# A change to a kernel

A Trainium2 kernel in raw Bass. Each change is traced through the code before it is run; then its result is given, and at the end why.

## The inputs

From the reference program:

~~~python
kernel_name = 'mk_macaron_d1_jaxref_r8_ea3c8a'
_drawn_inputs = setup_inputs
def setup_inputs(seed: int=0):
    np.random.seed(seed)
    _w = jnp.asarray
    def _L0_attn_setup():
        import jax, jax.numpy as jnp
        import numpy as np
        B, S, D_MODEL = (2, 256, 128)
        NUM_HEADS, ATTN_DIM = (16, 64)
        key = jax.random.key(seed)
        ks = jax.random.split(key, 9)
        scale = 1.0 / np.sqrt(D_MODEL)
        states = jax.random.normal(ks[0], (B, S, D_MODEL), dtype=jnp.float32)
        Wq = jax.random.normal(ks[1], (D_MODEL, NUM_HEADS * ATTN_DIM), dtype=jnp.float32) * scale
        bq = jnp.zeros((NUM_HEADS * ATTN_DIM,), dtype=jnp.float32)
        Wk = jax.random.normal(ks[2], (D_MODEL, NUM_HEADS * ATTN_DIM), dtype=jnp.float32) * scale
        bk = jnp.zeros((NUM_HEADS * ATTN_DIM,), dtype=jnp.float32)
        Wv = jax.random.normal(ks[3], (D_MODEL, NUM_HEADS * ATTN_DIM), dtype=jnp.float32) * scale
        bv = jnp.zeros((NUM_HEADS * ATTN_DIM,), dtype=jnp.float32)
        Wo = jax.random.normal(ks[4], (NUM_HEADS * ATTN_DIM, D_MODEL), dtype=jnp.float32) * scale
        bo = jnp.zeros((D_MODEL,), dtype=jnp.float32)
        return {'states': states, 'Wq': Wq, 'bq': bq, 'Wk': Wk, 'bk': bk, 'Wv': Wv, 'bv': bv, 'Wo': Wo, 'bo': bo}
    _L0_attn_in = _L0_attn_setup()
    def _L0_ffn_setup():
        import jax, jax.numpy as jnp
        import numpy as np
        B, S, D = (4, 256, 128)
        E = 8
        DFF = 512
        CAP_FACTOR = 1.25
        key = jax.random.key(seed)
        ks = jax.random.split(key, 4)
        std_gate = float(np.sqrt(0.1 / D))
        inputs = jax.random.normal(ks[0], (B, S, D), dtype=jnp.float32)
        gate_w = jax.random.normal(ks[1], (E, D), dtype=jnp.float32) * std_gate
        w1 = jax.random.normal(ks[2], (E, D, DFF), dtype=jnp.float32) * (1.0 / np.sqrt(D))
        b1 = jnp.zeros((E, DFF), dtype=jnp.float32)
        w2 = jax.random.normal(ks[3], (E, DFF, D), dtype=jnp.float32) * (1.0 / np.sqrt(DFF))
        b2 = jnp.zeros((E, D), dtype=jnp.float32)
        return {'inputs': inputs, 'gate_w': gate_w, 'w1': w1, 'b1': b1, 'w2': w2, 'b2': b2}
    _L0_ffn_in = _L0_ffn_setup()
    _d = {'L0_attn_states': _L0_attn_in['states'], 'L0_attn_Wq': _L0_attn_in['Wq'], 'L0_attn_bq': _L0_attn_in['bq'], 'L0_attn_Wk': _L0_attn_in['Wk'], 'L0_attn_bk': _L0_attn_in['bk'], 'L0_attn_Wv': _L0_attn_in['Wv'], 'L0_attn_bv': _L0_attn_in['bv'], 'L0_attn_Wo': _L0_attn_in['Wo'], 'L0_attn_bo': _L0_attn_in['bo'], 'L0_ffn_gate_w': _L0_ffn_in['gate_w'], 'L0_ffn_w1': _L0_ffn_in['w1'], 'L0_ffn_b1': _L0_ffn_in['b1'], 'L0_ffn_w2': _L0_ffn_in['w2'], 'L0_ffn_b2': _L0_ffn_in['b2']}
    _x0 = _d['L0_attn_states']
    _d['L0_attn_states'] = jax.random.normal(jax.random.fold_in(jax.random.key(seed), 1), (4, 512, 128), dtype=_x0.dtype)
    del _x0
    return _d
def setup_inputs(seed=0):
    import zlib
    import numpy as np
    out = dict(_drawn_inputs(seed))
    spreads = {'L0_attn_bq': (0.0, 0.685),
     'L0_attn_bk': (0.0, 0.8),
     'L0_attn_bv': (0.0, 0.1),
     'L0_attn_bo': (0.0, 0.1),
     'L0_ffn_b1': (0.0, 0.509),
     'L0_ffn_b2': (0.0, 0.385)}
    factors = {}
    for name, (base, spread) in spreads.items():
        noise = np.random.default_rng([zlib.crc32(name.encode()), seed]).standard_normal(out[name].shape)
        drawn = base * np.exp(spread * noise) if base else spread * noise
        out[name] = jnp.asarray(drawn.astype(out[name].dtype))
    for name, factor in factors.items():
        out[name] = (out[name] * factor).astype(out[name].dtype)
    return out
~~~

## The kernel

This version passes the check below. Parts that the changes do not touch are left out, as marked.

~~~python
from contextlib import ExitStack
import numpy as np
import concourse.bass as bass
from concourse import mybir
F32 = mybir.dt.float32
F16 = mybir.dt.float16
BF16 = mybir.dt.bfloat16
U32 = mybir.dt.uint32
# ... lines 9 to 22 stand in the diff
CAP = 320
SLOTS = E * CAP
DFF = 512
FT = DFF // P
NPAIR = 8
HD = 64
# ... lines 29 to 35 stand in the diff
POOL_LOWS = [(0, 0), (0, 1), (2, 0), (2, 1)]
V_LOWS = [(1, 0), (1, 1)]
X_STATS, X_APPLY, X_TURN = {0: 2, 1: 3}, {0: 1, 1: 2, 2: 3}, {1: 1, 2: 2, 3: 3}
B1_COL, BQ_COL, BK_COL, BO_COL, GW_COL, ROWS = 0, 32, 40, 48, 49, 57
class Steps:
    def __init__(self, eng, sem, base, total):
        self.eng, self.sem, self.base, self.total, self.k = eng, sem, base, total, 0
    def done(self, ins):
        self.k += 1
        ins.then_inc(self.sem, 1)
        self.eng.wait_ge(self.sem, self.base + self.k)
    def end(self):
        assert self.k == self.total, (self.k, self.total)
def macaron(nc, x_d, wq, bq, wk, bk, wv, bv, wo, bo, gate_w, w1, b1, w2, b2, out):
    ctx = ExitStack()
    with ctx:
        def sb(name, shape, dt):
            return ctx.enter_context(nc.sbuf_tensor(name, shape, dt))
# ... lines 54 to 57 left out
        disp = [nc.dram_tensor(f"disp{k}", [SLOTS + NTOK, ROW], F32, kind="Internal").ap() for k in range(2)]
        ytok = [nc.dram_tensor(f"ytok{k}", [NTOK + SLOTS, P], F32, kind="Internal").ap() for k in range(2)]
        x_v = x_d.rearrange("b s d -> (b s) d").rearrange("(t p) d -> p t d", p=P)
        out_v = out.rearrange("b s d -> (b s) d").rearrange("(t p) d -> p t d", p=P)
        y_v = [y[0:NTOK, :].rearrange("(t p) d -> p t d", p=P) for y in ytok]
        X = sb("X", [P, NT, P], F32)
        XN = sb("XN", [P, NT, ROW], F32)
# ... lines 65 to 69 left out
        Wf = sb("Wf", [P, 4096], F32)
# ... lines 71 to 74 left out
        b2bc = sb("b2bc", [P, E * P], F32)
        rows = sb("rows", [ROWS, P], F32)
        RT = sb("RT", [P, ROWS], F32)
        empty = sb("empty", [P, SLOTS // P, ROW], F32)
        identf = sb("identf", [P, P], F32)
        identb = sb("identb", [P, P], BF16)
        onesb = sb("onesb", [P, P], BF16)
        lower = sb("lower", [P, P], BF16)
        maskn = sb("maskn", [P, P], BF16)
        pick = sb("pick", [P, E], F32)
        ebase = sb("ebase", [P, E], F32)
        tok = sb("tok", [P, NT], F32)
        number = sb("number", [P, NT], U32)
# ... lines 88 to 93 stand in the diff
        r0 = sb("r0", [P, NT], F32)
        ra = sb("ra", [P, NT], F32)
        rb = sb("rb", [P, NT], F32)
# ... lines 97 to 110 left out
        base = sb("base", [P, NT], F32)
# ... lines 112 to 117 left out
        idx = sb("idx", [P, NT], U32)
        XE = [sb(f"XE{u}", [P, 3, ROW], F32) for u in range(2)]
        nxt = [sb(f"nxt{u}", [P, 3], U32) for u in range(2)]
        who = [sb(f"who{u}", [P, 3], U32) for u in range(2)]
# ... lines 122 to 126 left out
        am = sb("am", [P, 8], F32)
# ... lines 128 to 131 left out
        Pf = [[sb(f"Pf{h}", [P, 1280], F32) for h in range(2)], [Wf[:, 1280 * h:1280 * (h + 1)] for h in range(2)]]
        Tv = [sb("Tv", [P, GN], F32), Wf[:, 2560:2560 + GN]]
# ... lines 134 to 138 left out
        CT = sb("CT", [P, NPAIR, GN], F32)
        yT = sb("yT", [P, GN], F32)
# ... lines 141 to 151 stand in the diff
        S = {n: sem(n) for n in names}
        w1_in, w2_in = [S["w1_in0"], S["w1_in1"]], [S["w2_in0"], S["w2_in1"]]
        xe_in, y_sc = [S["xe_in0"], S["xe_in1"]], [S["y_sc0"], S["y_sc1"]]
        half = lambda h: slice(HD * h, HD * h + HD)
        gsem = [sem(f"gathered{g}") for g in range(NG)]
        x_in = [sem(f"x_in{k}") for k in range(NS)]
# ... lines 158 to 161 left out
        def score_bank(h, c):
            return sc[2 * h + (c == 1)]
        @block.sync
        def _(sp):
            def load_w1(e, u):
                sp.dma_start(W1[u][:], w1[bass.ds(e, 1), :, :].rearrange("a d f -> (a d) f")).then_inc(w1_in[u], 16)
            def load_w2(e, u):
                sp.dma_start(W2[u][:], w2[bass.ds(e, 1), :, :].rearrange("a (t p) d -> p (a t) d", p=P)).then_inc(w2_in[u], 16)
            def load_tokens(e, u, phase):
# ... lines 171 to 192 stand in the diff
                n0 = E * phase
                def first_layer(e, u):
                    sp.wait_ge(S["xe_ready"], n0 + e + 1)
                    load_tokens(e + 2, u, phase)
                    sp.wait_ge(S["h_ps"], FT * (n0 + e + 1))
                    load_w1(e + 2, u)
                def second_layer(e, u):
                    sp.wait_ge(S["y_ps"], n0 + e + 1)
                    load_w2(e + 2, u)
                first_layer(0, 0)
                with sp.Fori(0, E // 2 - 2) as ee:
# ... lines 204 to 210 left out
                for u in range(2):
                    sp.wait_ge(y_sc[u], 48 * (E // 2) * (phase + 1))
                for g in range(NG):
                    sp.dma_start(G[:, GT * g:GT * g + GT, :], y_v[phase][:, GT * g:GT * g + GT, :]).then_inc(gsem[g], 16)
            with sp.Fori(0, NG) as g:
                sp.wait_ge(S["combined"], NG + 1 + g)
                sp.dma_start(out_v[:, bass.ds(GT * g, GT), :], X[:, bass.ds(GT * g, GT), :]).then_inc(S["out_done"], 16)
# ... lines 218 to 246 stand in the diff
                pool.tensor_tensor(r0[:, a], ve[:, a], mhalf[:, a], ALU.pow).then_inc(S["rs_pow"], 1)
            def dispatch(n, phase, k0, tiles):
                pool.wait_ge(S["idx_ready"], n + 1)
                pool.sem_inc(S["passed"], 1)
                for t in range(k0, k0 + tiles):
                    pool.indirect_dma_start(disp[phase], bass.IndirectOffsetOnAxis(ap=idx[:, t:t + 1], axis=0),
                                            XN[:, t, :], None).then_inc(S["scattered"], 16)
            def experts(phase):
                with pool.Fori(0, E // 2) as ee:
                    for u in range(2):
                        pool.wait_ge(S["y_ready"], E * phase + 2 * ee + u + 1)
                        pool.sem_inc(S["passed"], 1)
                        for j in range(3):
# ... lines 260 to 276 stand in the diff
            def v_low(i, u):
                pool.wait_ge(S["v_hi"], i + 1)
# ... lines 279 to 291 left out
            def batch_inv_std(b):
                inv_std(NS + NG + b, 0, GT)
            def batch_dispatch(b):
                dispatch(NS + b, 1, 0, GT)
            inv_std(NS, 0, GT)
            inv_std(NS + 1, 0, GT)
            for r in range(NPAIR):
# ... lines 299 to 305 stand in the diff
                    batch_inv_std(0)
            with pool.Fori(2, NG) as b:
# ... lines 308 to 317 left out
        def _(act):
            act.sem_inc(S["yt"], 1)
            act.sem_inc(S["ct_ready"], 1)
            act.dma_start(rows[B1_COL:B1_COL + 32, :], b1.rearrange("e (t p) -> (e t) p", p=P)).then_inc(S["rows_in"], 16)
            act.dma_start(rows[BQ_COL:BQ_COL + 8, :], bq.rearrange("(r p) -> r p", p=P)).then_inc(S["rows_in"], 16)
# ... lines 323 to 334 stand in the diff
                        for ft in range(FT):
                            k = FT * (2 * ee + u) + ft
                            act.wait_ge(S["h_ps"], FT * E * phase + k + 1)
                            act.activation(hT[u][:, ft, :], hbank[ft][:, 0:CAP], ACT.Relu,
                                           bias=RT[:, bass.ds(B1_COL + k, 1)]).then_inc(S["h_ready"], 1)
            def copy_xt(n, g, ps):
                act.wait_ge(S["xt_ps"], n + 1)
                act.activation(xT[:, GN * g:GN * g + GN], ps[:], ACT.Copy).then_inc(S["xt_ready"], 1)
            def exp_logits(n, k0, tiles):
                act.wait_ge(S["dl_ready"], n + 1)
                act.activation(el[:, k0:k0 + tiles], dl[:, k0:k0 + tiles], ACT.Exp).then_inc(S["el_ready"], 1)
# ... lines 346 to 358 stand in the diff
                act.dma_start(bvf[32 * k:32 * k + 1, :], bv.rearrange("(a n) -> a n", a=1)).then_inc(S["bv_in"], 16)
            experts(0)
            split_x(0)
            unscale = am[:, 5:6]
            def tanh_qk(i, r):
# ... lines 364 to 367 left out
                act.activation(Tq[u][:], pj0[:], ACT.Tanh, bias=RT[:, BQ_COL + r:BQ_COL + r + 1], scale=unscale).then_inc(S["tq"], 1)
                act.wait_ge(S["k_ps"], i + 1)
                act.activation(Tk[u][:], pj1[:], ACT.Tanh, bias=RT[:, BK_COL + r:BK_COL + r + 1], scale=unscale).then_inc(S["tk"], 1)
            def tanh_v(i, u):
# ... lines 372 to 374 left out
                act.activation(Tv[u][:], pj0[:], ACT.Tanh, scale=unscale).then_inc(S["tv"], 1)
# ... lines 376 to 381 left out
            def exps(s, u, c):
                a, n, _ = CHUNKS[c]
                for h in range(2):
# ... lines 385 to 387 left out
                    act.activation(Pf[u][h][:, a:a + n], score_bank(h, c)[:, 0:n], ACT.Exp, scale=0.125,
                                   bias=pshift[:]).then_inc(S["exp_done"], 1)
            def copy_ct(t, r):
                act.wait_ge(S["ct_ps"], t + 1)
                act.activation(CT[:, r, :], tT[:], ACT.Copy).then_inc(S["ct_ready"], 1)
            def out_tanh(b, ps):
                act.wait_ge(S["wo_ps"], b + 1)
                act.activation(yT[:], ps[:], ACT.Tanh, bias=RT[:, BO_COL:BO_COL + 1]).then_inc(S["yt"], 1)
# ... lines 396 to 427 left out
        def _(pe):
            mm = nc.tensor.matmul
# ... lines 430 to 433 left out
            def logits(g, at, ps, done):
                for t in range(GT):
                    o = E * (GT * at + t)
                    last = mm(ps[:, o:o + E], xT[:, P * (GT * g + t):P * (GT * g + t) + P], RT[:, GW_COL:GW_COL + E],
                              start=True, stop=True)
                if done:
                    last.then_inc(S["logit_ps"], 1)
            def rank_tokens(n, k0, tiles, ps):
                pe.wait_ge(S["mask_ready"], n + 1)
                mm(ps[:, 0:tiles * E], lower[:], mask[:, k0:k0 + tiles, :].rearrange("p t e -> p (t e)"), start=True, stop=False)
                for t in range(tiles - 1):
                    mm(ps[:, E * (t + 1):tiles * E].rearrange("p (t e) -> p t e", e=E), onesb[:],
                       mask[:, k0 + t:k0 + t + 1, :].broadcast_to([P, tiles - 1 - t, E]), start=False, stop=t == tiles - 2)
                for t in range(tiles):
                    last = mm(ps[:, tiles * E:(tiles + 1) * E], onesb[:], mask[:, k0 + t, :], start=t == 0, stop=t == tiles - 1)
                last.then_inc(S["rank_ps"], 1)
            def experts(phase):
                def tokens(n, u, cnt):
                    pe.wait_ge(xe_in[u], 32 * (cnt + 1))
                    nc.tensor.transpose(tT[:, 0:P], XE[u][:, 0, 0:P], identf[:])
                    nc.tensor.transpose(tT[:, P:2 * P], XE[u][:, 1, 0:P], identf[:])
                    m = CAP - 2 * P
                    nc.tensor.transpose(tT[:, 2 * P:CAP], XE[u][0:m, 2, 0:P], identf[0:m, 0:m]).then_inc(S["xe_ps"], 1)
                def hidden(n, u, cnt, first=False):
                    pe.wait_ge(w1_in[u], 16 * (cnt + 1))
                    pe.wait_ge(S["xe_ready"], n + 1)
                    for ft in range(FT):
                        if not first:
                            pe.wait_ge(S["h_ready"], FT * (n - 1) + ft + 1)
                        mm(hbank[ft][:, 0:CAP], W1[u][:, P * ft:P * ft + P], xeT[:], start=True, stop=True).then_inc(S["h_ps"], 1)
                def outputs(n, u, cnt):
                    pe.wait_ge(w2_in[u], 16 * (cnt + 1))
                    ybank = (pj0, pj1)[u]
                    for j, m in enumerate((P, P, CAP - 2 * P)):
                        for ft in range(FT):
                            if j == 0:
                                pe.wait_ge(S["h_ready"], FT * n + ft + 1)
                            last = mm(ybank[0:m, P * j:P * j + P], hT[u][:, ft, P * j:P * j + m], W2[u][:, ft, :],
                                      start=ft == 0, stop=ft == FT - 1)
                    last.then_inc(S["y_ps"], 1)
                n0, c0 = E * phase, E // 2 * phase
# ... lines 475 to 482 left out
                        outputs(n, u, c0 + ee)
                hidden(n0 + E - 1, 1, c0 + E // 2 - 1)
# ... lines 485 to 515 stand in the diff
                if g:
                    pe.wait_ge(S["x_lo"], g)
                transpose_group(xa, tT, S["xa_ps"])
# ... lines 519 to 522 left out
            def qk(i, b, r):
# ... lines 524 to 528 left out
                for w, ps, done in ((0, pj0, "q_ps"), (1, pj1, "k_ps")):
                    if w and not first:
                        pe.wait_ge(S["tk"], i)
                    if w and r == 0 and not first:
                        pe.wait_ge(S["rank_read"], NS + b - 1)
                    for t, (wl, xl) in enumerate(TERMS):
                        last = mm(ps[:], wpart(w, wl, r), (XL if xl else XH)[:, bass.ds(GN * b, GN)],
                                  start=t == 0, stop=t == 2)
                    last.then_inc(S[done], 1)
            def v(i, b, r):
                pe.wait_ge(S["tq"], i + 1)
                for t in range(GT):
                    o = pj0[:, P * t:P * t + P]
                    for k, (wl, xl) in enumerate(TERMS):
                        mm(o, (XL if xl else XH)[:, bass.ds(GN * b + P * t, P)], wpart(2, wl, r), start=k == 0, stop=False)
                    last = mm(o, onesb[:], bvs[:, P * r:P * r + P], start=False, stop=True)
                last.then_inc(S["v_ps"], 1)
            def scores(s, u, c, bank_read=None):
# ... lines 547 to 557 left out
                for kt in kts:
                    o, w = KOFF[kt] - a, GN - P * kt
                    for h in range(2):
                        mm(score_bank(h, c)[:, o:o + w], Tk[u][half(h), P * kt:P * kt + P], Tq[u][half(h), P * kt:GN],
# ... lines 562 to 585 left out
            def context_t(t, u):
                pe.wait_ge(S["ctxn"], 2 * t + 2)
                tt_free(t)
                transpose_group(cn[u], tT, S["ct_ps"])
            def project_out(b, ps, first=0, end=NPAIR):
                tt_free(NPAIR * b + end)
                for r in range(first, end):
                    last = mm(ps[:], Wf[:, 3072 + P * r:3072 + P * r + P], CT[:, r, :], start=r == 0, stop=r == NPAIR - 1)
                if end == NPAIR:
                    last.then_inc(S["wo_ps"], 1)
            def turn_out(b):
                pe.wait_ge(S["yt"], b + 2)
                for t in range(GT):
                    last = nc.tensor.transpose(tT[:, P * t:P * t + P], yT[:, P * t:P * t + P], identf[:])
                last.then_inc(S["yt_ps"], 1)
            def turn_batch(b):
                pe.wait_ge(S["xn_ready"], NG + b + 1)
                transpose_group(XN, tT, S["xt_ps"])
            def route_logits(b, ps):
                pe.wait_ge(S["xt_ready"], NG + b + 1)
                logits(0, 0, ps, True)
            def rank_batch(b, ps):
                rank_tokens(NS + b, 0, GT, ps)
            def step(b, r, project=True, score=True, mix=True, turn=True, early=None, late=None, end=None,
# ... lines 610 to 630 left out
                if late:
                    pe.wait_ge(S["tk"], i + 1)
                    late()
                if mix:
                    context(i - 2, u, 1)
                if end:
                    pe.wait_ge(S["exp_done"], 6 * (i - 1) + 3)
# ... lines 638 to 643 stand in the diff
                     tt_read=(S["x_lo"], NG) if r == 3 else None)
            with pe.Fori(1, NG) as b:
                early = {3: lambda: project_out(b - 1, tT), 4: lambda: turn_out(b - 1), 6: lambda: turn_batch(b - 1)}
# ... lines 647 to 649 left out
                late = {7: lambda: rank_batch(b - 1, pj1)}
                end = {6: lambda: route_logits(b - 1, sc[1])}
                c1_read = {7: (S["dl_ready"], NS + b)}
                for r in range(NPAIR):
                    step(b, r, early=early.get(r), late=late.get(r), end=end.get(r),
                         c1_read=c1_read.get(r), tt_read=tt_read.get(r))
            step(NG, 0, project=False)
            pairs = NPAIR * NG
            pe.wait_ge(S["rank_read"], NS + NG - 1)
            project_out(NG - 1, pj1, 0, 6)
# ... lines 660 to 662 left out
            project_out(NG - 1, pj1, 6, 7)
            context_t(pairs - 1, 1)
            project_out(NG - 1, pj1, 7, 8)
# ... lines 666 to 668 left out
            route_logits(NG - 1, sc[1])
            rank_batch(NG - 1, sc[3])
            experts(1)
        @block.vector
        def _(dve):
            cnt = {"ln": 0}
            def ln_stats(n, first_tile, k0, tiles):
                s = Steps(dve, S["stat_step"], 2 * n, 2)
                dve.memset(spare[:], 0.0)
                for t in range(tiles):
                    last = dve.bn_stats(st[:, k0 + t, :], X[:, bass.ds(first_tile + t, 1), :].rearrange("p a d -> p (a d)"))
                s.done(last)
                dve.memset(spare[:], 0.0)
                for t in range(k0, k0 + tiles):
                    last = dve.bn_aggr(mv[:, t, :], st[:, t, :])
                s.done(last)
                a = slice(k0, k0 + tiles)
                dve.tensor_scalar(ve[:, a], mv[:, a, 1], EPS, None, ALU.add).then_inc(S["var_ready"], 1)
                s.end()
            def ln_scale(n, k0, tiles):
                s = Steps(dve, S["scale_step"], 3 * n, 3)
                dve.wait_ge(S["rs_pow"], n + 1)
                a = slice(k0, k0 + tiles)
# ... lines 692 to 694 left out
                s.end()
            def ln_apply(dst, first_tile, k0, tiles, done):
                for t in range(tiles):
                    xt = X[:, bass.ds(first_tile + t, 1), :].rearrange("p a d -> p (a d)")
# ... lines 699 to 705 stand in the diff
                dve.wait_ge(S["logit_ps"], n + 1)
                s.done(dve.tensor_reduce(mx[:, a], lg, X_AXIS, ALU.max))
                dve.tensor_tensor(dl[:, a], lg, wide(mx), ALU.subtract).then_inc(S["dl_ready"], 1)
                dve.wait_ge(S["dl_ready"], n + 1)
                s.done(dve.tensor_scalar(m0[:, a], dl[:, a], 0.0, None, ALU.is_equal))
# ... lines 711 to 717 stand in the diff
                dve.wait_ge(S["mask_ready"], n + 1)
                dve.tensor_tensor(bases[:, a], every(ebase), mask[:, a], ALU.mult)
                dve.wait_ge(S["rank_ps"], n + 1)
                s.done(dve.tensor_tensor(pos[:, a], ps[:, 0:tiles * E].rearrange("p (t e) -> p t e", e=E), every(carry), ALU.add))
                dve.tensor_reduce(base[:, a], bases[:, a], X_AXIS, ALU.add)
                dve.tensor_tensor(carry[:], carry[:], ps[:, tiles * E:(tiles + 1) * E], ALU.add).then_inc(S["rank_read"], 1)
                s.done(dve.tensor_tensor(ranks[:, a], pos[:, a], mask[:, a], ALU.mult))
                s.done(dve.tensor_reduce(rank[:, a], ranks[:, a], X_AXIS, ALU.add))
                dve.tensor_scalar(keep[:, a], rank[:, a], float(CAP), None, ALU.is_le)
                s.done(dve.tensor_tensor(slot[:, a], rank[:, a], base[:, a], ALU.add))
# ... lines 728 to 733 stand in the diff
                s.done(dve.scalar_tensor_tensor(wts[:, tiles_at], pr[:, a], 0.5, keep[:, a], ALU.mult, ALU.mult))
                s.end()
            def experts(phase):
                m = CAP - 2 * P
                def tokens(n, u, cnt):
                    dve.wait_ge(xe_in[u], 32 * (cnt + 1))
                    dve.tensor_copy(nxt[u][:, 0:2], XE[u][:, 0:2, P:ROW].rearrange("p j a -> p (j a)").bitcast(U32))
                    dve.tensor_copy(nxt[u][0:m, 2:3], XE[u][0:m, 2, P:ROW].bitcast(U32))
                    dve.wait_ge(S["xe_ps"], n + 1)
                    dve.tensor_copy(xeT[:], tT[:, 0:CAP]).then_inc(S["xe_ready"], 1)
                def keep_numbers(n, u, cnt):
# ... lines 745 to 748 left out
                    dve.tensor_copy(who[u][0:m, 2:3], nxt[u][0:m, 2:3]).then_inc(S["kept"], 1)
                def outputs(n, e, u):
                    yb = (pj0, pj1)[u]
                    dve.wait_ge(S["y_ps"], n + 1)
                    bias = b2bc[:, bass.ds(P * e, P)]
                    dve.tensor_tensor(Y[u][:, 0:2, :], yb[:, 0:2 * P].rearrange("p (j d) -> p j d", j=2),
                                      bias.unsqueeze(1).broadcast_to([P, 2, P]), ALU.add)
# ... lines 756 to 762 stand in the diff
                                             ALU.subtract).then_inc(S["w_split"], 1)
                n0, c0 = E * phase, E // 2 * phase
                tokens(n0, 0, c0)
                tokens(n0 + 1, 1, c0)
                def pair(ee, last):
                    for u in range(2):
                        e = 2 * ee + u
                        keep_numbers(n0 + e, u, c0 + ee)
                        if not last:
                            dve.wait_ge(S["kept"], n0 + e + 1)
                            tokens(n0 + e + 2, u, c0 + ee + 1)
                        if phase == 0:
# ... lines 775 to 780 left out
            def combine(phase, g):
                dve.wait_ge(gsem[g], 16 * (phase + 1))
                for t in range(GT * g, GT * g + GT):
                    last = dve.scalar_tensor_tensor(X[:, t, :], G[:, t, :], wts[:, t:t + 1], X[:, t, :], ALU.mult, ALU.add)
                last.then_inc(S["combined"], 1)
            dve.memset(carry[:], 0.0).then_inc(S["carry0"], 1)
            def first_stats(k):
                dve.wait_ge(x_in[k], 16)
                ln_stats(k, FIRST[k][0], *FIRST[k])
            def first_apply(k):
                t0, tiles = FIRST[k]
# ... lines 792 to 826 stand in the diff
            s.done(dve.tensor_scalar(am[:, 5:6], am[:, 3:4], 2.0 ** -14, None, ALU.mult))
            s.end()
            dve.wait_ge(S["b2_in"], 16)
            experts(0)
            dve.wait_ge(S["bv_in"], 48)
            dve.wait_ge(S["bvs_zero"], 1)
            s = Steps(dve, S["bv_ready"], 0, 8)
            s.done(dve.tensor_scalar(bvr, bvf[:], am[:, 4:5], None, ALU.mult))
# ... lines 835 to 841 left out
            s.end()
            def x_stats(g):
                combine(0, g)
                dve.wait_ge(S["combined"], g + 1)
                ln_stats(NS + g, GT * g, 0, GT)
            def x_apply(g):
                ln_scale(NS + g, 0, GT)
# ... lines 849 to 851 left out
            def x_low(g):
                dve.wait_ge(S["x_hi"], g + 1)
                dve.tensor_tensor(XL[:, GN * g:GN * g + GN], tT[:], XH[:, GN * g:GN * g + GN], ALU.subtract).then_inc(S["x_lo"], 1)
# ... lines 855 to 871 left out
            def normalise(c, u, h):
                heads = cx[:, 0:GT * (HD + 1)].rearrange("p (t d) -> p t d", d=HD + 1)
# ... lines 874 to 880 left out
            def step(b, r, score=True, mix=True, turn=True, between=None, late=None):
# ... lines 882 to 892 left out
                if late:
                    late()
# ... lines 895 to 897 left out
            def add_out(b):
                dve.wait_ge(S["yt_ps"], b + 1)
                xg = X[:, bass.ds(GT * b, GT), :]
                dve.tensor_tensor(xg, xg, tT[:].rearrange("p (t d) -> p t d", d=P), ALU.add).then_inc(S["x_added"], 1)
                dve.wait_ge(S["x_added"], b + 1)
            def norm_batch(n, g):
                ln_scale(NS + NG - 1 + n, 0, GT)
                dve.wait_ge(S["scattered"], 16 * (NT + GT * g))
                dve.tensor_copy(XN[:, 0:GT, P:ROW].rearrange("p t a -> p (t a)").bitcast(U32), number[:, bass.ds(GT * g, GT)])
# ... lines 907 to 914 left out
                if r in X_STATS:
                    x_stats(X_STATS[r])
# ... lines 917 to 931 stand in the diff
            normalise(NPAIR * NG - 2, 0, 1)
            normalise(NPAIR * NG - 1, 1, 0)
            normalise(NPAIR * NG - 1, 1, 1)
# ... lines 935 to 943 stand in the diff
_INS = ["L0_attn_states", "L0_attn_Wq", "L0_attn_bq", "L0_attn_Wk", "L0_attn_bk", "L0_attn_Wv", "L0_attn_bv",
        "L0_attn_Wo", "L0_attn_bo", "L0_ffn_gate_w", "L0_ffn_w1", "L0_ffn_b1", "L0_ffn_w2", "L0_ffn_b2"]
# ... lines 946 to 958 left out
~~~

## The check

Each version is built for the chip and then run in the instruction-level simulator with its race detector on. The run must end, and the outputs must be finite and agree with the reference within bounds. A version can fail by a data race, a semaphore race, a deadlock, NaN or inf, wrong values, a read of memory that it has not written, or a refusal by the build. The simulator fills memory that was never written with NaN and refuses most reads of bytes that still belong to an earlier tile.

## Change 1, to the kernel above

~~~diff
--- before.py
+++ after.py
@@ -9,14 +9,13 @@
 ALU = mybir.AluOpType
 ACT = mybir.ActivationFunctionType
 X_AXIS = mybir.AxisListType.X
-ABSMAX = bass.bass_isa.ReduceOp.max
 P = 128
 NTOK = 2048
 NT = 16
 GT = 4
 NG = NT // GT
 GN = GT * P
-FIRST = ((0, 4), (4, 4), (8, 8))
+FIRST = tuple((GT * g, GT) for g in range(NG))
 NS = len(FIRST)
 ROW = P + 1
 E = 8
@@ -29,7 +28,8 @@
 EPS = 1e-5
 NEG = -30000.0
 LN_PSHIFT = float(np.log(16.0))
-ROUTE_STEPS = 13
+CHOOSE_STEPS, PLACE_STEPS, WEIGHT_STEPS = 4, 6, 3
+WPART = 3072 // E
 KOFF = [0, 512, 1024, 896]
 CHUNKS = [(0, 512, [0]), (512, 512, [1, 3]), (1024, 256, [2])]
 ORDER = [(c, h) for c in range(3) for h in range(2)]
@@ -88,6 +88,8 @@
         mhalf = sb("mhalf", [P, NT], F32)
         pshift = sb("pshift", [P, 1], F32)
         spare = sb("spare", [P, 1], F32)
+        onesf = sb("onesf", [1, P], F32)
+        amr = sb("amr", [1, 1], F32)
         st = sb("st", [P, NT, 6], F32)
         mv = sb("mv", [P, NT, 2], F32)
         ve = sb("ve", [P, NT], F32)
@@ -141,11 +143,11 @@
         sc = [bank(f"sc{i}") for i in range(4)]
         pj0, pj1, cx, tT = bank("pj0"), bank("pj1"), bank("cx"), bank("tT")
         hbank = sc
-        names = """w_in rows_in b2_in bv_in slots_empty consts bvs_zero bv_zero pool_const rt_ps rt_ready
+        names = """w_in wo_in rows_in b2_in bv_in slots_empty ytok_zero consts bvs_zero bv_zero pool_const rt_ps rt_ready
             carry0 stat_step scale_step var_ready rs_pow xn_ready xa_ready xa_ps xt_ps xt_ready
-            logit_ps dl_ready el_ready mask_ready rank_ps rank_read route_step idx_ready scattered
+            logit_ps dl_ready el_ready mask_ready rank_ps rank_read choose_step place_step weight_step idx_ready scattered
             w1_in0 w1_in1 w2_in0 w2_in1 xe_in0 xe_in1 xe_ps xe_ready h_ps h_ready y_ps y_ready y_sc0 y_sc1
-            kept combined passed amax amax_all wscale bv_ready w_split w_ready
+            kept combined passed amax amax_t amax_row amax_all wscale bv_ready w_split w_ready
             q_ps k_ps v_ps tq tk tv v_hi v_lo
             s_ps exp_done p_hi p_lo_v p_lo_p ctx_ps rden_ready ctxn ct_ps ct_ready wo_ps yt yt_ps x_added
             x_hi x_lo out_done""".split()
@@ -171,22 +173,30 @@
                 d = disp[phase]
                 sp.dma_start(XE[u][:, 0:2, :], d[bass.ds(e * CAP, 2 * P), :].rearrange("(p j) d -> p j d", j=2)).then_inc(xe_in[u], 16)
                 sp.dma_start(XE[u][0:CAP - 2 * P, 2, :], d[bass.ds(e * CAP + 2 * P, CAP - 2 * P), :]).then_inc(xe_in[u], 16)
-            def fill(phase):
+            def fill_slots(phase):
                 sp.dma_start(disp[phase][0:SLOTS, :].rearrange("(p j) d -> p j d", p=P), empty[:]).then_inc(S["slots_empty"], 16)
-                sp.dma_start(ytok[phase][0:NTOK, :].rearrange("(p j) d -> p j d", p=P), empty[:, 0:NT, 0:P]).then_inc(S["slots_empty"], 16)
+            def fill_tokens(phase):
+                sp.dma_start(ytok[phase][0:NTOK, :].rearrange("(p j) d -> p j d", p=P), empty[:, 0:NT, 0:P]).then_inc(S["ytok_zero"], 16)
             for k, (t0, tiles) in enumerate(FIRST):
                 sp.dma_start(X[:, t0:t0 + tiles, :], x_v[:, t0:t0 + tiles, :]).then_inc(x_in[k], 16)
             for phase in range(2):
                 if phase:
                     sp.wait_ge(S["y_ps"], E)
+                    fill_slots(1)
+                    fill_tokens(1)
                 else:
-                    sp.wait_ge(S["consts"], 2)
-                    fill(0)
+                    sp.wait_ge(S["consts"], 1)
+                    fill_slots(0)
+                    for k, w in enumerate((wq, wk, wv)):
+                        sp.dma_start(Wf[:, 1024 * k:1024 * (k + 1)], w).then_inc(S["w_in"], 16)
                 for u in range(2):
                     load_w1(u, u)
                     load_w2(u, u)
-                if phase:
-                    fill(1)
+                if not phase:
+                    fill_tokens(0)
+                    sp.dma_start(b2bc[:], b2.rearrange("e d -> (e d)").partition_broadcast(P)).then_inc(S["b2_in"], 16)
+                    sp.dma_start(Wf[:, 3072:4096].rearrange("p (r d) -> p r d", d=P),
+                                 wo.rearrange("(r p) d -> p r d", p=P)).then_inc(S["wo_in"], 16)
                 sp.wait_ge(S["scattered"], 16 * NT * (phase + 1))
                 load_tokens(0, 0, phase)
                 load_tokens(1, 1, phase)
@@ -218,29 +228,24 @@
             sp.wait_ge(S["out_done"], 16 * NG)
         @block.gpsimd
         def _(pool):
-            pool.memset(mhalf[:], -0.5)
+            pool.memset(empty[:], 0.0).then_inc(S["pool_const"], 1)
             pool.memset(identf[:], 0.0).then_inc(S["pool_const"], 1)
-            pool.memset(identb[:], 0.0).then_inc(S["pool_const"], 1)
-            pool.memset(onesb[:], 1.0).then_inc(S["pool_const"], 1)
-            pool.memset(maskn[:], 0.0).then_inc(S["pool_const"], 1)
+            pool.wait_ge(S["pool_const"], 1)
+            pool.iota(empty[:, :, P:ROW].bitcast(U32), [[1, SLOTS // P], [1, 1]], base=NTOK,
+                      channel_multiplier=SLOTS // P).then_inc(S["consts"], 1)
+            pool.wait_ge(S["pool_const"], 2)
+            pool.affine_select(out=identf[:], in_=identf[:], compare_op=ALU.not_equal, fill=1.0, base=0,
+                               pattern=[[-1, P]], channel_multiplier=1).then_inc(S["consts"], 1)
+            pool.memset(mhalf[:], -0.5).then_inc(S["pool_const"], 1)
             pool.memset(lower[:], 1.0).then_inc(S["pool_const"], 1)
-            pool.wait_ge(S["pool_const"], 5)
-            for m in (identf, identb):
-                pool.affine_select(out=m[:], in_=m[:], compare_op=ALU.not_equal, fill=1.0, base=0,
-                                   pattern=[[-1, P]], channel_multiplier=1)
-            pool.affine_select(out=maskn[:], in_=maskn[:], compare_op=ALU.is_ge, fill=NEG, base=0,
-                               pattern=[[1, P]], channel_multiplier=-1)
+            pool.memset(onesb[:], 1.0)
+            pool.wait_ge(S["pool_const"], 4)
             pool.affine_select(out=lower[:], in_=lower[:], compare_op=ALU.is_ge, fill=0.0, base=0,
                                pattern=[[1, P]], channel_multiplier=-1)
             pool.iota(pick[:], [[-1, E]], base=E, channel_multiplier=0, allow_small_or_imprecise_dtypes=True)
             pool.iota(ebase[:], [[CAP, E]], base=-1, channel_multiplier=0, allow_small_or_imprecise_dtypes=True)
             pool.iota(tok[:], [[P, NT]], base=SLOTS, channel_multiplier=1, allow_small_or_imprecise_dtypes=True)
-            pool.iota(number[:], [[P, NT]], base=0, channel_multiplier=1)
-            pool.memset(pshift[:], LN_PSHIFT).then_inc(S["consts"], 1)
-            pool.memset(empty[:], 0.0).then_inc(S["pool_const"], 1)
-            pool.wait_ge(S["pool_const"], 6)
-            pool.iota(empty[:, :, P:ROW].bitcast(U32), [[1, SLOTS // P], [1, 1]], base=NTOK,
-                      channel_multiplier=SLOTS // P).then_inc(S["consts"], 1)
+            pool.iota(number[:], [[P, NT]], base=0, channel_multiplier=1).then_inc(S["consts"], 1)
             def inv_std(n, k0, tiles):
                 a = slice(k0, k0 + tiles)
                 pool.wait_ge(S["var_ready"], n + 1)
@@ -260,17 +265,27 @@
                             m = min(P, CAP - P * j)
                             pool.indirect_dma_start(ytok[phase], bass.IndirectOffsetOnAxis(ap=who[u][0:m, j:j + 1], axis=0),
                                                     Y[u][0:m, j, :], None).then_inc(y_sc[u], 16)
-            for k, (t0, tiles) in enumerate(FIRST):
-                inv_std(k, t0, tiles)
+            inv_std(0, *FIRST[0])
+            inv_std(1, *FIRST[1])
             pool.memset(bvf[:], 0.0).then_inc(S["bv_zero"], 1)
+            inv_std(2, *FIRST[2])
             pool.memset(bvs[:], 0.0).then_inc(S["bvs_zero"], 1)
+            inv_std(3, *FIRST[3])
+            pool.memset(onesf[:], 1.0).then_inc(S["pool_const"], 1)
+            pool.memset(identb[:], 0.0).then_inc(S["pool_const"], 1)
+            pool.memset(maskn[:], 0.0).then_inc(S["pool_const"], 1)
+            pool.memset(pshift[:], LN_PSHIFT)
             for u in range(2):
                 pool.memset(Vh[u][:, :, :, HD:HD + 1], 1.0)
-            pool.wait_ge(S["slots_empty"], 32)
+            pool.wait_ge(S["slots_empty"], 16)
             for k, (t0, tiles) in enumerate(FIRST):
                 dispatch(k, 0, t0, tiles)
-            pool.wait_ge(S["amax"], 1)
-            pool.partition_all_reduce(am[:, 1:2], am[:, 0:1], P, ABSMAX).then_inc(S["amax_all"], 1)
+            pool.wait_ge(S["pool_const"], 7)
+            pool.affine_select(out=identb[:], in_=identb[:], compare_op=ALU.not_equal, fill=1.0, base=0,
+                               pattern=[[-1, P]], channel_multiplier=1)
+            pool.affine_select(out=maskn[:], in_=maskn[:], compare_op=ALU.is_ge, fill=NEG, base=0,
+                               pattern=[[1, P]], channel_multiplier=-1).then_inc(S["consts"], 1)
+            pool.wait_ge(S["ytok_zero"], 16)
             experts(0)
             def low(dst, src, hi, done):
                 pool.tensor_tensor(dst, src, hi, ALU.subtract).then_inc(done, 1)
@@ -299,7 +314,8 @@
                 step(0, r, score=r > 0)
                 if r in X_STATS:
                     inv_std(NS + X_STATS[r], 0, GT)
-            pool.wait_ge(S["slots_empty"], 64)
+            pool.wait_ge(S["slots_empty"], 32)
+            pool.wait_ge(S["ytok_zero"], 32)
             for r in range(NPAIR):
                 step(1, r)
                 if r == 4:
@@ -323,12 +339,8 @@
             act.dma_start(rows[BK_COL:BK_COL + 8, :], bk.rearrange("(r p) -> r p", p=P)).then_inc(S["rows_in"], 16)
             act.dma_start(rows[BO_COL:BO_COL + 1, :], bo.rearrange("(r p) -> r p", p=P)).then_inc(S["rows_in"], 16)
             act.dma_start(rows[GW_COL:GW_COL + 8, :], gate_w).then_inc(S["rows_in"], 16)
-            act.dma_start(b2bc[:], b2.rearrange("e d -> (e d)").partition_broadcast(P)).then_inc(S["b2_in"], 16)
             act.wait_ge(S["rt_ps"], 1)
             act.activation(RT[:], pj0[:, 0:ROWS], ACT.Copy).then_inc(S["rt_ready"], 1)
-            for k, w in enumerate((wq, wk, wv)):
-                act.dma_start(Wf[:, 1024 * k:1024 * (k + 1)], w).then_inc(S["w_in"], 16)
-            act.dma_start(Wf[:, 3072:4096].rearrange("p (r d) -> p r d", d=P), wo.rearrange("(r p) d -> p r d", p=P)).then_inc(S["w_in"], 16)
             def experts(phase):
                 with act.Fori(0, E // 2) as ee:
                     for u in range(2):
@@ -346,13 +358,11 @@
             def split_x(g):
                 act.wait_ge(S["xa_ps"], g + 1)
                 act.activation(XH[:, GN * g:GN * g + GN], tT[:], ACT.Copy).then_inc(S["x_hi"], 1)
-            copy_xt(0, 0, sc[0])
-            copy_xt(1, 1, sc[1])
-            exp_logits(0, *FIRST[0])
-            copy_xt(2, 2, sc[0])
-            copy_xt(3, 3, sc[1])
-            exp_logits(1, *FIRST[1])
-            exp_logits(2, *FIRST[2])
+            for g in range(NG):
+                copy_xt(g, g, sc[g % 2])
+                if g:
+                    exp_logits(g - 1, *FIRST[g - 1])
+            exp_logits(NG - 1, *FIRST[NG - 1])
             for k in range(3):
                 if k == 0:
                     act.wait_ge(S["bv_zero"], 1)
@@ -485,31 +495,41 @@
                 outputs(n0 + E - 2, 0, c0 + E // 2 - 1)
                 pe.wait_ge(S["y_ready"], n0 + E - 2)
                 outputs(n0 + E - 1, 1, c0 + E // 2 - 1)
-            pe.wait_ge(S["consts"], 1)
+            pe.wait_ge(S["consts"], 2)
             pe.wait_ge(S["rows_in"], 80)
             nc.tensor.transpose(pj0[:, 0:ROWS], rows[:], identf[0:ROWS, 0:ROWS]).then_inc(S["rt_ps"], 1)
             pe.wait_ge(S["rt_ready"], 1)
-            lbank, rbank = (pj0, cx, sc[2]), (pj1, sc[3], tT)
+            lbank, rbank = (pj0, cx, sc[2], pj0), (pj1, sc[3], tT, pj1)
             def turn_first(g):
                 pe.wait_ge(S["xn_ready"], g + 1)
                 if g >= 2:
                     pe.wait_ge(S["xt_ready"], g - 1)
                 transpose_group(XN[:, GT * g:GT * g + GT], sc[g % 2], S["xt_ps"])
-            def first_logits(g, k):
-                t0, tiles = FIRST[k]
+            def first_logits(g):
                 pe.wait_ge(S["xt_ready"], g + 1)
-                logits(g, g - t0 // GT, lbank[k], GT * (g + 1) == t0 + tiles)
+                if g == 3:
+                    pe.wait_ge(S["dl_ready"], 1)
+                logits(g, 0, lbank[g], True)
+            def first_rank(g):
+                if g == 3:
+                    pe.wait_ge(S["rank_read"], 1)
+                rank_tokens(g, *FIRST[g], rbank[g])
             turn_first(0)
-            first_logits(0, 0)
+            first_logits(0)
             turn_first(1)
-            first_logits(1, 1)
-            rank_tokens(0, *FIRST[0], rbank[0])
+            first_rank(0)
+            first_logits(1)
+            first_rank(1)
             turn_first(2)
+            first_logits(2)
             turn_first(3)
-            first_logits(2, 2)
-            rank_tokens(1, *FIRST[1], rbank[1])
-            first_logits(3, 2)
-            rank_tokens(2, *FIRST[2], rbank[2])
+            first_rank(2)
+            first_logits(3)
+            first_rank(3)
+            pe.wait_ge(S["amax"], 1)
+            nc.tensor.transpose(cx[0:1, 0:P], am[:, 0:1], identf[:]).then_inc(S["amax_t"], 1)
+            pe.wait_ge(S["amax_row"], 1)
+            mm(cx[:, P:P + 1], onesf[:], amr[:], start=True, stop=True).then_inc(S["amax_all"], 1)
             experts(0)
             def norm_x(g):
                 pe.wait_ge(S["xa_ready"], g + 1)
@@ -638,6 +658,8 @@
                     end()
             pe.wait_ge(S["w_split"], E)
             pe.wait_ge(S["bv_ready"], 8)
+            pe.wait_ge(S["consts"], 4)
+            pe.wait_ge(S["wo_in"], 16)
             for r in range(NPAIR):
                 turned = r in X_TURN
                 step(0, r, score=r > 0, mix=r > 1, turn=r > 2, early=(lambda: norm_x(X_TURN[r])) if turned else None,
@@ -699,7 +721,8 @@
                     last = dve.tensor_scalar(dst[:, t, 0:P], xt, mv[:, k0 + t, 0:1], rstd[:, k0 + t:k0 + t + 1],
                                              ALU.subtract, ALU.mult)
                 last.then_inc(done, 1)
-            def choose(s, n, k0, tiles, ps):
+            def choose(n, k0, tiles, ps):
+                s = Steps(dve, S["choose_step"], CHOOSE_STEPS * n, CHOOSE_STEPS)
                 a = slice(k0, k0 + tiles)
                 lg = ps[:, 0:tiles * E].rearrange("p (t e) -> p t e", e=E)
                 wide = lambda v: v[:, a].unsqueeze(2).broadcast_to([P, tiles, E])
@@ -711,7 +734,9 @@
                 s.done(dve.tensor_tensor(ms[:, a], m0[:, a], pick[:].unsqueeze(1).broadcast_to([P, tiles, E]), ALU.mult))
                 s.done(dve.tensor_reduce(m2[:, a], ms[:, a], X_AXIS, ALU.max))
                 dve.tensor_tensor(mask[:, a], ms[:, a], wide(m2), ALU.is_equal).then_inc(S["mask_ready"], 1)
-            def place(s, n, first_tile, k0, tiles, ps):
+                s.end()
+            def place(n, first_tile, k0, tiles, ps):
+                s = Steps(dve, S["place_step"], PLACE_STEPS * n, PLACE_STEPS)
                 a = slice(k0, k0 + tiles)
                 every = lambda v: v[:].unsqueeze(1).broadcast_to([P, tiles, E])
                 tiles_at = bass.ds(first_tile, tiles)
@@ -728,6 +753,11 @@
                 s.done(dve.tensor_tensor(sd[:, a], slot[:, a], tok[:, tiles_at], ALU.subtract))
                 s.done(dve.tensor_tensor(sk[:, a], sd[:, a], keep[:, a], ALU.mult))
                 dve.tensor_tensor(idx[:, a], sk[:, a], tok[:, tiles_at], ALU.add).then_inc(S["idx_ready"], 1)
+                s.end()
+            def weigh(n, first_tile, k0, tiles):
+                s = Steps(dve, S["weight_step"], WEIGHT_STEPS * n, WEIGHT_STEPS)
+                a = slice(k0, k0 + tiles)
+                tiles_at = bass.ds(first_tile, tiles)
                 dve.wait_ge(S["el_ready"], n + 1)
                 s.done(dve.tensor_reduce(se[:, a], el[:, a], X_AXIS, ALU.add))
                 s.done(dve.reciprocal(pr[:, a], se[:, a]))
@@ -756,7 +786,7 @@
                     dve.tensor_tensor(Y[u][0:m, 2, :], yb[0:m, 2 * P:3 * P], b2bc[0:m, bass.ds(P * e, P)],
                                       ALU.add).then_inc(S["y_ready"], 1)
                 def split_weights(e):
-                    part = bass.ds(512 * e, 512)
+                    part = bass.ds(WPART * e, WPART)
                     dve.tensor_scalar(WH[:, part], Wf[:, part], am[:, 4:5], None, ALU.mult).then_inc(S["w_ready"], 1)
                     dve.wait_ge(S["w_ready"], e + 1)
                     dve.scalar_tensor_tensor(WL[:, part], Wf[:, part], am[:, 4:5], WH[:, part], ALU.mult,
@@ -792,35 +822,42 @@
                 ln_scale(k, t0, tiles)
                 for t in range(t0, t0 + tiles, GT):
                     ln_apply(XN[:, t:t + GT], t, t, GT, S["xn_ready"])
-            steps = [Steps(dve, S["route_step"], ROUTE_STEPS * k, ROUTE_STEPS) for k in range(NS)]
             def first_choose(k):
-                choose(steps[k], k, *FIRST[k], (pj0, cx, sc[2])[k])
+                choose(k, *FIRST[k], (pj0, cx, sc[2], pj0)[k])
             def first_place(k):
-                place(steps[k], k, FIRST[k][0], *FIRST[k], (pj1, sc[3], tT)[k])
+                place(k, FIRST[k][0], *FIRST[k], (pj1, sc[3], tT, pj1)[k])
             first_stats(0)
             first_stats(1)
             first_apply(0)
-            first_stats(2)
             first_apply(1)
-            dve.wait_ge(S["consts"], 2)
+            dve.wait_ge(S["consts"], 3)
             dve.wait_ge(S["carry0"], 1)
             dve.tensor_copy(XN[:, :, P:ROW].rearrange("p t a -> p (t a)").bitcast(U32), number[:])
+            first_stats(2)
             first_choose(0)
-            first_apply(2)
+            first_stats(3)
             first_place(0)
             first_choose(1)
+            first_apply(2)
             first_place(1)
+            first_apply(3)
             first_choose(2)
             first_place(2)
+            first_choose(3)
+            first_place(3)
+            for k in range(NS):
+                weigh(k, FIRST[k][0], *FIRST[k])
             dve.memset(carry[:], 0.0).then_inc(S["carry0"], 1)
-            dve.wait_ge(S["w_in"], 64)
+            dve.wait_ge(S["w_in"], 48)
             s = Steps(dve, S["wscale"], 0, 8)
-            s.done(dve.tensor_reduce(am[:, 0:1], Wf[:], X_AXIS, ALU.max))
-            s.done(dve.tensor_reduce(am[:, 6:7], Wf[:], X_AXIS, ALU.min))
+            s.done(dve.tensor_reduce(am[:, 0:1], Wf[:, 0:3072], X_AXIS, ALU.max))
+            s.done(dve.tensor_reduce(am[:, 6:7], Wf[:, 0:3072], X_AXIS, ALU.min))
             s.done(dve.tensor_scalar(am[:, 7:8], am[:, 6:7], -1.0, None, ALU.mult))
             dve.tensor_tensor(am[:, 0:1], am[:, 0:1], am[:, 7:8], ALU.max).then_inc(S["amax"], 1)
+            dve.wait_ge(S["amax_t"], 1)
+            dve.tensor_reduce(amr[:], cx[0:1, 0:P], X_AXIS, ALU.max).then_inc(S["amax_row"], 1)
             dve.wait_ge(S["amax_all"], 1)
-            s.done(dve.tensor_scalar(am[:, 2:3], am[:, 1:2], 1e-30, None, ALU.max))
+            s.done(dve.tensor_scalar(am[:, 2:3], cx[:, P:P + 1], 1e-30, None, ALU.max))
             s.done(dve.tensor_scalar(am[:, 3:4].bitcast(U32), am[:, 2:3].bitcast(U32), 0x7F800000, None, ALU.bitwise_and))
             s.done(dve.reciprocal(am[:, 6:7], am[:, 3:4]))
             s.done(dve.tensor_scalar(am[:, 4:5], am[:, 6:7], 2.0 ** 14, None, ALU.mult))
@@ -917,15 +954,14 @@
             dve.wait_ge(S["carry0"], 2)
             def batch_stats(b):
                 ln_stats(NS + NG + b, GT * b, 0, GT)
-            def batch_place(b, s, ps):
-                place(s, NS + b, GT * b, 0, GT, ps)
+            def batch_place(b, ps):
+                place(NS + b, GT * b, 0, GT, ps)
+                weigh(NS + b, GT * b, 0, GT)
             with dve.Fori(1, NG) as b:
                 for r in range(NPAIR):
-                    if r == 7:
-                        s = Steps(dve, S["route_step"], ROUTE_STEPS * (NS + b - 1), ROUTE_STEPS)
                     step(b, r, between={4: lambda: add_out(b - 1), 5: lambda: norm_batch(b, b - 1),
-                                        7: lambda: choose(s, NS + b - 1, 0, GT, sc[1])}.get(r),
-                         late=(lambda: batch_place(b - 1, s, pj1)) if r == 7 else None)
+                                        7: lambda: choose(NS + b - 1, 0, GT, sc[1])}.get(r),
+                         late=(lambda: batch_place(b - 1, pj1)) if r == 7 else None)
                     if r == 4:
                         batch_stats(b - 1)
             step(NG, 0)
@@ -935,9 +971,8 @@
             add_out(NG - 1)
             batch_stats(NG - 1)
             norm_batch(NG, NG - 1)
-            s = Steps(dve, S["route_step"], ROUTE_STEPS * (NS + NG - 1), ROUTE_STEPS)
-            choose(s, NS + NG - 1, 0, GT, sc[1])
-            batch_place(NG - 1, s, sc[3])
+            choose(NS + NG - 1, 0, GT, sc[1])
+            batch_place(NG - 1, sc[3])
             experts(1)
             for g in range(NG):
                 combine(1, g)
~~~

### Trace

1. The hunks in order.
- `FIRST` becomes four groups of 4 tiles, so NS = 4. `ABSMAX` goes.
- Step constants are split 4/6/3, and `WPART` = 384.
- `onesf` [1,128] and `amr` [1,1] are new.
- Semaphores `wo_in`, `ytok_zero`, `choose_step`, `place_step`, `weight_step`, `amax_t` and `amax_row` are new.
- SP: the fill is split in two, and the Wf, `b2bc` and wo loads arrive here.
- Pool: constants are reordered, with new `consts` values, and the all-reduce is removed.
- ACT: the weight loads leave and the copy/exp loop is re-rolled.
- PE: four logit/rank groups on (pj0, cx, sc[2], pj0) and (pj1, sc[3], tT, pj1), then a transpose and a matmul in cx.
- PE: `consts` 4 and `wo_in` are waited for after `experts(0)`.
- DVE: `choose`/`place`/`weigh` split, a new first-phase order, the maximum through cx, and batch calls to match.

2. Step counts. `choose` has four `s.done`: mx, m0, ms, m2. `place` has pos, ranks, rank, slot, sd, sk, which is 6. `weigh` has se, pr, wts, which is 3. Old sum 13, new sum 13. The `wscale` run makes three before `amax` and five after (am 2, 3, 6, 4, 5): 8. All match.

3. Pool constants. `pool_const` counts empty 1, identf 2, mhalf 3, lower 4, onesf 5, identb 6, maskn 7. The waits 1, 2, 4, 7 stand before the selects and the iota that use those buffers. The increments come from one queue, which the Trainium skill's PSUM page calls strict FIFO for GpSimd. By its GPSIMD page an instruction completes when all eight cores are done, each core taking its shares in order, so a later increment covers the earlier `onesb` memset.

4. `consts` counts: empty's iota 1, identf 2, number 3, maskn 4. SP waits for 1 before it reads `empty`. PE waits for 2 before it uses `identf`. DVE waits for 3 before pick, ebase, tok and number. `onesb` and `lower` reach PE through DVE's wait for 3 and then `mask_ready`. `identb` and `maskn` are ordered by PE's `consts` wait of 4. `pshift` precedes that increment on Pool, and ACT reads it after PE's scores. Each is closed.

5. SP loads. In phase 0 `fill_slots(0)` gives `slots_empty` 16, which Pool awaits before dispatch; `ytok_zero` 16 is awaited before `experts(0)`. In phase 1 the waits are 32 and 32. `w_in` totals 48 and DVE waits for 48. Columns 3072:4096 are no longer in the reductions, which read `Wf[:, 0:3072]`; their first reader, `project_out`, follows `wo_in` 16. `split_weights` covers 8 × 384 = 3072 columns. Only q, k, v need scaling, since `project_out` reads raw `Wf`.

6. Can the new interleaving deadlock? DVE: apply 0 and 1, consts, stats 2, choose 0, stats 3, place 0, choose 1, apply 2, place 1, apply 3, choose 2, place 2, choose 3, place 3. PE: turn 0, logits 0, turn 1, rank 0, logits 1, rank 1, turn 2, logits 2, turn 3, rank 2, logits 3, rank 3. `choose(1)` needs logits 1, which needs rank 0, which needs mask 1 from `choose(0)`; that is earlier. Turn 2 needs `apply(2)`, which sits before `place(1)`. Turn 3 needs `apply(3)`, after `place(1)`, whose rank 1 PE issues earlier. ACT copies group 2 after exp 0, which needs only dl 1. No cycle.

7. Bank reuse. Logits 3 go into pj0 after `dl_ready` 1; DVE's two reads of pj0 end with the dl subtract that increments it. Rank 3 goes into pj1 after `rank_read` 1, whose carry add is the last PSUM read of `place(0)`. sc[0] is reused after `xt_ready` 1. The cx transpose follows `amax`, which DVE issues after all `choose` calls have been stepped through. These hold.

8. The maximum through PE. `transpose(cx[0:1, 0:P], am[:, 0:1], identf[:])` waits for `amax`. DVE reduces the row into `amr` after `amax_t`; PE waits for `amax_row`, then runs `mm(cx[:, P:P + 1], onesf[:], amr[:], ...)`. The shapes are lhsT [1,128] and rhs [1,1], giving [128,1], which is legal. DVE reads one PSUM operand per instruction. `amr` is ordered.

9. Who orders `onesf`? Its writer is Pool: `pool.memset(onesf[:], 1.0).then_inc(S["pool_const"], 1)`, placed after `inv_std(3, *FIRST[3])`. The printed waits on `pool_const` are Pool's own 1, 2, 4 and 7. PE waits for `consts` 4, which would cover it, only after `experts(0)`, whereas the matmul stands before `experts(0)`. PE has seen `consts` 2 directly and 3 through DVE; both increments precede the memset on Pool.

10. Is there an indirect path? The last Pool increment that DVE consumes before `amax_row` is `rs_pow` 4, in `first_apply(3)`; it comes from `inv_std(3)`, the instruction just before the memset. `place` and `weigh` wait only for `mask_ready`, `rank_ps`, `el_ready` and their own steps. ACT's exps wait for `dl_ready`; its copies wait for `xt_ps`; `bv_zero` is earlier on Pool still and comes after the exps. `w_in` depends on `consts` 1. Dispatch's `scattered` and `passed` follow the memset, but the printed chain to the matmul takes neither. The left-out tail of `ln_scale` has three lines, matching its three steps. No edge closes this.

11. So the memset of `onesf` and PE's read of it are unordered. In time the memset is short and DVE still has `apply(3)`, two chooses and two places to run, so the values would probably be right. The removed all-reduce ran on Pool itself; the replacement has PE read the new operand `onesf` without a wait for its memset.

12. Remaining places. `weigh` reads `keep`, written before stepped instructions of `place`, and `el` after `el_ready`. The batch calls use n = NS + b − 1 consistently for `choose`, `place` and `weigh`. `qk`'s `rank_read` of NS + b − 1 equals 4 plus the finished batches. No further fault.

13. The forecast is a data race on `onesf`, between Pool's memset and PE's broadcast matmul. It is independent of the values, and nothing else found competes with it. The residual doubt is an ordering edge in an omitted line.

Verdict before the run: it fails with a data race (chance of passing: 14 in 100).

### Result

The version failed with a data race.

~~~text
RaceCondition: Single-core race (core 0)
READ(onesf) without proper synchronization with prior op WRITE(onesf) which is Pool instruction #24, but this READ is only synchronized with Pool instructions through #23.
Prior Instruction I-324 :  PL Memset out=[dt.float32@onesf_set:[[128, 1], [1, 128]]] mode=Const constant=1065353216  update:S[pool_const]++1
Current Instruction I-1953 :  PE Matmult wait:S[amax_row]>=1 out=[dt.float32@cx_set+128:[[512, 128], [1, 1]]] in=[dt.float32@amr_set:[[1, 1], [1, 1]], dt.float32@onesf_set:[[128, 1], [1, 128]]] start_tensor_calc=True stop_tensor_calc=True tile_size=(32, 128) tile_position=(0, 0)  update:S[amax_all]++1
~~~

## Trying a fix

Step 9 found it: Pool memset I-324, Pool instruction #24, writes `onesf`, while PE matmul I-1953 reads it synchronized only through #23. PE must wait for `pool_const` 5, the memset's own increment; waiting for `consts` 4 would add unrelated mask work. No other printed reader shows this slip.

~~~diff
--- before.py
+++ after.py
@@ -529,4 +529,5 @@
             pe.wait_ge(S["amax"], 1)
             nc.tensor.transpose(cx[0:1, 0:P], am[:, 0:1], identf[:]).then_inc(S["amax_t"], 1)
+            pe.wait_ge(S["pool_const"], 5)
             pe.wait_ge(S["amax_row"], 1)
             mm(cx[:, P:P + 1], onesf[:], amr[:], start=True, stop=True).then_inc(S["amax_all"], 1)
~~~

The fifth `pool_const` increment belongs to the `onesf` memset, so the matmul now follows its writer. Increments 6 and 7 come later on the same Pool queue and are ordered after the five counted. Pool reaches the memset after `inv_std(3, *FIRST[3])`, which needs nothing from this matmul, so no cycle arises. The remaining risk is a second fault hidden behind the first, in the reordered constants or a left-out line; a pass is likely. Chance of passing: 86 in 100.

The patched version passed the check.

The run confirms that the race on `onesf` is gone and that the check finds no second fault behind it; the patched version was not run on a chip. The patch cures the fault and keeps the whole change, giving up only PE's freedom to run this matmul before the memset has completed. Another place to mend is the writer: DVE could set `onesf` before the reduction that raises `amax_row`, which PE already awaits. Pool's memset and its increment would then go, and Pool's wait for `pool_const` 7 would have to become 6, or Pool would wait forever. This was not run.

## Why change 1 failed

The rule comes from the message: a read on another engine must be synchronised with the writing engine's instructions through the write, and order after an earlier instruction of the writing engine does not cover it. Before the change `partition_all_reduce` ran on Pool and had no ones operand, so no other engine read a constant there.

The architecture page of the Trainium skill calls unsynchronised access a real hazard. On a chip nothing orders the pair, though the memset has the rest of routing and the weight reductions to land in. Harm is possible, not run.

The trace in hindsight. Steps 9 and 10 decided it, and they hold: step 9 listed the `pool_const` and `consts` waits, and step 10 placed DVE's last Pool increment just before the memset, relying partly on three left-out lines of `ln_scale`. The message settles step 13's doubt about an ordering edge in an omitted line: there is none. The recounts hold: 4 + 6 + 3 = 13, 8 × 384 = 3072, `pool_const` 7. The trace named no second fault, and the patched version showed none.

To carry over. When a change makes an engine read a buffer that another engine writes, a constant included, find the semaphore increment, on a compute instruction or a drain at or after that write in the writer's queue, which the reading engine awaits, directly or through another engine, before the first read.
